# A change to a kernel

A Trainium2 kernel in raw Bass. Each change is traced through the code before it is run; then its result is given, and at the end why.

## The reference

~~~python
import numpy as np
import jax
import jax.numpy as jnp
def _softmax(x, axis=-1):
    return jax.nn.softmax(x, axis=axis)
def _gelu(x):
    return jax.nn.gelu(x, approximate=True)
def _silu(x):
    return jax.nn.silu(x)
def _sigmoid(x):
    return jax.nn.sigmoid(x)
def _layernorm(x, axis=-1, eps=1e-05):
    m = jnp.mean(x, axis=axis, keepdims=True)
    v = jnp.var(x, axis=axis, keepdims=True)
    return (x - m) / jnp.sqrt(v + eps)
def _scatter_add(tgt, idx, src, axis=0):
    return tgt.at[idx].add(src)
def _segment_sum(src, seg, n):
    return jax.ops.segment_sum(src, seg, n)
kernel_name = 'mk_adj_resnorm_d1_adj_r2_907d80'
def setup_inputs(seed: int=0):
    np.random.seed(seed)
    _w = jnp.asarray
    def _rec_inputs():
        import jax
        import jax.numpy as jnp
        _gk = jax.random.key(seed)
        x = -0.000929 + 1 * jax.random.normal(jax.random.fold_in(_gk, 1), (8192, 64), jnp.float32)
        _w = (1.0 + jnp.arange(8192, dtype=jnp.float32)) ** (-0.5)
        _w = _w / _w.mean()
        _pij = jnp.clip(0.000244141 * _w[:, None] * _w[None, :], 0.0, 1.0)
        _a = jax.random.uniform(jax.random.fold_in(_gk, 2), (8192, 8192)) < _pij
        _a = jnp.logical_or(_a, jnp.eye(8192, dtype=bool))
        _af = _a.astype(jnp.float32)
        _af = _af * jax.random.uniform(jax.random.fold_in(_gk, 3), (8192, 8192), jnp.float32, 0.05, 1)
        adj = _af
        return (x, adj)
    x, adj = _rec_inputs()
    def _L0_gnn_setup():
        import jax, jax.numpy as jnp
        import numpy as np
        P_DROP = 0.1
        key = jax.random.key(seed)
        k1, k2, k3 = jax.random.split(key, 3)
        N, D = (8192, 64)
        x = jax.random.normal(k1, (N, D), dtype=jnp.float32)
        adj = jax.random.uniform(k2, (N, N), dtype=jnp.float32)
        u = jax.random.uniform(k3, (N, D), dtype=jnp.float32)
        return {'x': x, 'adj': adj, 'u': u}
    _L0_gnn_all = _L0_gnn_setup()
    _L0_gnn_in = {k: v for k, v in _L0_gnn_all.items() if k in ('u',)}
    del _L0_gnn_all
    return {'x': x, 'adj': adj, 'L0_gnn_u': _L0_gnn_in['u']}
def reference(x, adj, L0_gnn_u):
    import jax
    import jax.numpy as jnp
    def _L0_gnn_ref(x, adj, u):
        import jax, jax.numpy as jnp
        import numpy as np
        P_DROP = 0.1
        keep = (u >= P_DROP).astype(x.dtype)
        x_drop = x * keep / (1.0 - P_DROP)
        return jnp.matmul(adj, x_drop)
    x = _layernorm(x + _L0_gnn_ref(x, adj, L0_gnn_u), axis=-1)
    return x
_drawn_inputs = setup_inputs
def setup_inputs(seed=0):
    import zlib
    import numpy as np
    out = dict(_drawn_inputs(seed))
    spreads = {}
    factors = {}
    for name, (base, spread) in spreads.items():
        noise = np.random.default_rng([zlib.crc32(name.encode()), seed]).standard_normal(out[name].shape)
        drawn = base * np.exp(spread * noise) if base else spread * noise
        out[name] = jnp.asarray(drawn.astype(out[name].dtype))
    for name, factor in factors.items():
        out[name] = (out[name] * factor).astype(out[name].dtype)
    return out
~~~

## The kernel

This version passes the check below.

~~~python
import concourse.bass as bass
from concourse import mybir
from contextlib import ExitStack
N = 8192
D = 64
P = 128
NB = N // P
COLS = 512
CHUNKS = N // COLS
J = COLS // P
SLOTS = 16
PB = NB // SLOTS
NARROW = 2
LAST_J = J // NARROW
LAST_COLS = LAST_J * P
LAST_PB = PB * COLS // LAST_COLS
LAST_SLOTS = NB // LAST_PB
TAIL_PARTS = (4, 4)
FINAL = CHUNKS - 2 + NARROW
XQ = 4
XB = NB // XQ
P_DROP = 0.1
EPS = 1e-5
def graph_layernorm(nc, x, adj, adj_last, u, out):
    fp32 = mybir.dt.float32
    ALU = mybir.AluOpType
    ACT = mybir.ActivationFunctionType
    AX_X = mybir.AxisListType.X
    ctx = ExitStack()
    with ctx:
        def sb(name, shape):
            return ctx.enter_context(nc.sbuf_tensor(name, shape, fp32))
        def pb(name, shape):
            return ctx.enter_context(nc.psum_tensor(name, shape, fp32))
        def sem(name):
            return ctx.enter_context(nc.semaphore(name))
        pieces = [sb(f"piece{s}", [P, PB, COLS]) for s in range(SLOTS)]
        x_sb = sb("x_sb", [P, NB, D])
        u_sb = sb("u_sb", [P, NB, D])
        xdrop = sb("xdrop", [P, NB, D])
        node_sum = sb("node_sum", [P, 2, NB])
        fold = sb("fold", [P, D])
        eps = sb("eps", [P, 1])
        sums_T = sb("sums_T", [P, 2, COLS])
        y = sb("y", [P, 2, J, D])
        squares = sb("squares", [P, J, D])
        square_sum = sb("square_sum", [P, J])
        std = sb("std", [P, J])
        rstd = sb("rstd", [P, J])
        rows = sb("rows", [P, 2, J, D])
        acc = [pb(f"acc{i}", [P, COLS]) for i in range(2)]
        folded = [pb(f"folded{i}", [P, J, D]) for i in range(2)]
        last_parts = [(sum(TAIL_PARTS[:n]), TAIL_PARTS[n]) for n in range(len(TAIL_PARTS))]
        narrow = [piece[:, :, :].rearrange("p b i -> p (b i)").rearrange("p (b i) -> p b i", i=LAST_COLS)
                  for piece in pieces]
        part_in = [sem(f"part_in{n}") for n in range(len(TAIL_PARTS))]
        piece_in = [sem(f"piece_in{s}") for s in range(SLOTS)]
        x_in = [sem(f"x_in{q}") for q in range(XQ)]
        piece_used = sem("piece_used")
        sums_copied = sem("sums_copied")
        folded_ready = sem("folded_ready")
        y_ready = sem("y_ready")
        dropped = sem("dropped")
        fold_zero = sem("fold_zero")
        fold_half = sem("fold_half")
        fold_ready = sem("fold_ready")
        eps_ready = sem("eps_ready")
        masked = sem("masked")
        node_sum_ready = sem("node_sum_ready")
        x_centred = sem("x_centred")
        squares_ready = sem("squares_ready")
        var_ready = sem("var_ready")
        std_ready = sem("std_ready")
        rstd_ready = sem("rstd_ready")
        rows_ready = sem("rows_ready")
        stored = [sem(f"stored{i}") for i in range(2)]
        block = ctx.enter_context(nc.Block())
        @block.sync
        def _(sp):
            def load(c, s):
                sp.dma_start(pieces[s][:, :, :], adj[c * SLOTS + s, :, :, :]).then_inc(piece_in[s], 16)
            for s in range(SLOTS):
                load(0, s)
            with sp.Fori(1, CHUNKS - 1) as c:
                for s in range(SLOTS):
                    sp.wait_ge(piece_used, c * SLOTS + (s + 1 - SLOTS))
                    load(c, s)
            for s in range(SLOTS):
                sp.wait_ge(piece_used, (CHUNKS - 2) * SLOTS + s + 1)
                if s < SLOTS - 1:
                    sp.dma_start(narrow[s], adj_last[s, :, :, :]).then_inc(piece_in[s], 16)
                else:
                    for n, (b, size) in enumerate(last_parts):
                        sp.dma_start(narrow[s][:, b:b + size, :],
                                     adj_last[s, :, b:b + size, :]).then_inc(part_in[n], 16)
        @block.gpsimd
        def _(pool):
            nc.gpsimd.memset(eps[:, :], EPS).then_inc(eps_ready, 1)
            nc.gpsimd.memset(fold[:, :], 0.0).then_inc(fold_zero, 1)
            pool.wait_ge(fold_zero, 1)
            nc.gpsimd.affine_select(out=fold[:, :], in_=fold[:, :], compare_op=ALU.not_equal, fill=1.0, base=0,
                                    pattern=[[-1, D]], channel_multiplier=1).then_inc(fold_half, 1)
            pool.wait_ge(fold_half, 1)
            nc.gpsimd.affine_select(out=fold[:, :], in_=fold[:, :], compare_op=ALU.not_equal, fill=1.0, base=-D,
                                    pattern=[[-1, D]], channel_multiplier=1).then_inc(fold_ready, 1)
        @block.tensor
        def _(pe):
            def products(i, piece, k0, blocks, cols):
                for b in range(blocks):
                    k = k0 + b
                    h = b % 2
                    last = nc.tensor.matmul(acc[i][D * h:D * h + D, 0:cols], xdrop[:, k, :], piece[:, b, :],
                                            start=(k < 2), stop=(k >= NB - 2))
                last.then_inc(piece_used, 1)
            def multiply(c, i, s):
                pe.wait_ge(piece_in[s], c * 16 + 16)
                products(i, pieces[s], s * PB, PB, COLS)
            def fold_rows(c, i, nj=J):
                pe.wait_ge(sums_copied, c + 1)
                for j in range(nj):
                    last = nc.tensor.matmul(folded[i][:, j, :], sums_T[:, i, j * P:j * P + P], fold[:, :],
                                            start=True, stop=True)
                last.then_inc(folded_ready, 1)
            def wide(c, i):
                multiply(c, i, 0)
                fold_rows(c - 1, 1 - i)
                for s in range(1, SLOTS):
                    multiply(c, i, s)
            for s in range(SLOTS):
                if s % (SLOTS // XQ) == 0:
                    pe.wait_ge(dropped, s // (SLOTS // XQ) + 1)
                multiply(0, 0, s)
            pe.wait_ge(fold_ready, 1)
            wide(1, 1)
            with pe.Fori(1, (CHUNKS - 2) // 2) as t:
                for i in range(2):
                    c = t * 2 + i
                    pe.wait_ge(sums_copied, c - 1)
                    wide(c, i)
            pe.wait_ge(sums_copied, CHUNKS - 3)
            wide(CHUNKS - 2, 0)
            for m in range(NARROW):
                c = CHUNKS - 1 + m
                i = c % 2
                pe.wait_ge(sums_copied, c - 1)
                for n in range(LAST_SLOTS):
                    s = m * LAST_SLOTS + n
                    if s < SLOTS - 1:
                        pe.wait_ge(piece_in[s], 16 * CHUNKS)
                        products(i, narrow[s], n * LAST_PB, LAST_PB, LAST_COLS)
                    else:
                        for part, (b, size) in enumerate(last_parts):
                            pe.wait_ge(part_in[part], 16)
                            products(i, narrow[s][:, b:b + size, :], n * LAST_PB + b, size, LAST_COLS)
                    if n == 0:
                        fold_rows(c - 1, 1 - i, nj=LAST_J if m else J)
            fold_rows(FINAL, FINAL % 2, nj=LAST_J)
        @block.scalar
        def _(act):
            for q in range(XQ):
                for dst, src in ((x_sb, x), (u_sb, u)):
                    act.dma_start(dst[:, q * XB:q * XB + XB, :], src[:, q * XB:q * XB + XB, :]).then_inc(x_in[q], 16)
            act.wait_ge(eps_ready, 1)
            def step(c, i, used, block0, again=True, nj=J):
                act.wait_ge(piece_used, used)
                if again:
                    act.wait_ge(folded_ready, c - 1)
                nc.scalar.copy(sums_T[:, i, 0:nj * P], acc[i][:, 0:nj * P]).then_inc(sums_copied, 1)
                act.wait_ge(var_ready, c + 1)
                nc.scalar.activation(std[:, 0:nj], square_sum[:, 0:nj], ACT.Sqrt, bias=eps[:, :],
                                     scale=1.0 / D).then_inc(std_ready, 1)
                act.wait_ge(rows_ready, c + 1)
                act.dma_start(out[:, bass.ds(block0, nj), :], rows[:, i, 0:nj, :]).then_inc(stored[i], 16)
            def wide(c, i, again=True):
                step(c, i, c * SLOTS + SLOTS, c * J, again)
            wide(0, 0, again=False)
            wide(1, 1, again=False)
            with act.Fori(1, (CHUNKS - 2) // 2) as t:
                for i in range(2):
                    wide(t * 2 + i, i)
            wide(CHUNKS - 2, 0)
            for m in range(NARROW):
                c = CHUNKS - 1 + m
                used = (CHUNKS - 1) * SLOTS + (m + 1) * LAST_SLOTS
                if c == FINAL:
                    used += len(TAIL_PARTS) - 1
                step(c, c % 2, used, NB - J + m * LAST_J, nj=LAST_J)
            for i in range(2):
                act.wait_ge(stored[i], 16 * ((FINAL + 2 - i) // 2))
        @block.vector
        def _(dve):
            def quarter(q):
                return slice(q * XB, q * XB + XB)
            def centre(out, in_, q, which, ready):
                n = which * XQ + q + 1
                nc.vector.reduce_sum(node_sum[:, which, quarter(q)], in_[:, quarter(q), :],
                                     AX_X).then_inc(node_sum_ready, 1)
                dve.wait_ge(node_sum_ready, n)
                sums = node_sum[:, which, quarter(q)].unsqueeze(2).to_broadcast([P, XB, D])
                nc.vector.scalar_tensor_tensor(out=out[:, quarter(q), :], in0=sums, scalar=-1.0 / D,
                                               in1=in_[:, quarter(q), :], op0=ALU.mult,
                                               op1=ALU.add).then_inc(ready, 1)
            for q in range(XQ):
                dve.wait_ge(x_in[q], 32)
                nc.vector.scalar_tensor_tensor(out=u_sb[:, quarter(q), :], in0=u_sb[:, quarter(q), :], scalar=P_DROP,
                                               in1=x_sb[:, quarter(q), :], op0=ALU.is_ge,
                                               op1=ALU.mult).then_inc(masked, 1)
                dve.wait_ge(masked, q + 1)
                centre(xdrop, u_sb, q, 0, dropped)
            for q in range(XQ):
                centre(x_sb, x_sb, q, 1, x_centred)
            dve.wait_ge(x_centred, XQ)
            def normalise(c, i, block0, stores=None, nj=J):
                def per_row(v):
                    return v[:, 0:nj].unsqueeze(2).to_broadcast([P, nj, D])
                dve.wait_ge(folded_ready, c + 1)
                nc.vector.scalar_tensor_tensor(out=y[:, i, 0:nj, :], in0=folded[i][:, 0:nj, :],
                                               scalar=1.0 / (1.0 - P_DROP), in1=x_sb[:, bass.ds(block0, nj), :],
                                               op0=ALU.mult, op1=ALU.add).then_inc(y_ready, 1)
                dve.wait_ge(y_ready, c + 1)
                nc.vector.tensor_tensor(squares[:, 0:nj, :], y[:, i, 0:nj, :], y[:, i, 0:nj, :],
                                        ALU.mult).then_inc(squares_ready, 1)
                dve.wait_ge(squares_ready, c + 1)
                nc.vector.reduce_sum(square_sum[:, 0:nj], squares[:, 0:nj, :], AX_X).then_inc(var_ready, 1)
                dve.wait_ge(std_ready, c + 1)
                nc.vector.reciprocal(rstd[:, 0:nj], std[:, 0:nj]).then_inc(rstd_ready, 1)
                if stores is not None:
                    dve.wait_ge(stored[i], stores)
                dve.wait_ge(rstd_ready, c + 1)
                nc.vector.tensor_tensor(rows[:, i, 0:nj, :], y[:, i, 0:nj, :], per_row(rstd),
                                        ALU.mult).then_inc(rows_ready, 1)
                dve.wait_ge(rows_ready, c + 1)
            normalise(0, 0, 0)
            normalise(1, 1, J)
            with dve.Fori(1, (CHUNKS - 2) // 2) as t:
                for i in range(2):
                    c = t * 2 + i
                    normalise(c, i, c * J, stores=t * 16)
            normalise(CHUNKS - 2, 0, (CHUNKS - 2) * J, stores=16 * ((CHUNKS - 2) // 2))
            for m in range(NARROW):
                c = CHUNKS - 1 + m
                normalise(c, c % 2, NB - J + m * LAST_J, stores=16 * (c // 2), nj=LAST_J)
def kernel(x, adj, L0_gnn_u):
    import numpy as np
    import concourse.bacc as bacc
    from concourse.bass_utils import run_bass_kernel_spmd
    nc = bacc.Bacc("TRN2", target_bir_lowering=False, num_devices=1)
    fp32 = mybir.dt.float32
    a = np.asarray(adj).reshape(P, CHUNKS, J, P, SLOTS, PB)[:, :CHUNKS - 1].transpose(1, 4, 3, 5, 2, 0)
    z = np.asarray(adj).reshape(P, CHUNKS, NARROW, LAST_J, P, LAST_SLOTS, LAST_PB)[:, -1].transpose(1, 4, 3, 5, 2, 0)
    arrays = {
        "x": np.ascontiguousarray(x).reshape(P, NB, D),
        "adj": np.ascontiguousarray(a).reshape((CHUNKS - 1) * SLOTS, P, PB, COLS),
        "adj_last": np.ascontiguousarray(z).reshape(SLOTS, P, LAST_PB, LAST_COLS),
        "u": np.ascontiguousarray(L0_gnn_u).reshape(P, NB, D),
    }
    args = [nc.dram_tensor(n, v.shape, fp32, kind="ExternalInput").ap() for n, v in arrays.items()]
    out = nc.dram_tensor("out", (P, NB, D), fp32, kind="ExternalOutput").ap()
    graph_layernorm(nc, *args, out)
    r = run_bass_kernel_spmd(nc, [arrays], core_ids=[0])
    return r.results[0]["out"].reshape(N, D)
~~~

## The check

Each version is built for the chip and then run in the instruction-level simulator with its race detector on. The run must end, and the outputs must be finite and agree with the reference within bounds. A version can fail by a data race, a semaphore race, a deadlock, NaN or inf, wrong values, a read of memory that it has not written, or a refusal by the build. The simulator fills memory that was never written with NaN and refuses most reads of bytes that still belong to an earlier tile.

## Change 1, to the kernel above

~~~diff
--- before.py
+++ after.py
@@ -8,19 +8,19 @@
 COLS = 512
 CHUNKS = N // COLS
 J = COLS // P
-SLOTS = 16
+SLOTS = 4
 PB = NB // SLOTS
 NARROW = 2
 LAST_J = J // NARROW
 LAST_COLS = LAST_J * P
 LAST_PB = PB * COLS // LAST_COLS
 LAST_SLOTS = NB // LAST_PB
-TAIL_PARTS = (4, 4)
 FINAL = CHUNKS - 2 + NARROW
-XQ = 4
-XB = NB // XQ
+GROUP = 4
 P_DROP = 0.1
+KEEP = 1.0 - P_DROP
 EPS = 1e-5
+PARTS = ((26, 6), (15, 17), (14, 11, 7), (2, 8, 6, 5, 4, 3, 2, 2))
 def graph_layernorm(nc, x, adj, adj_last, u, out):
     fp32 = mybir.dt.float32
     ALU = mybir.AluOpType
@@ -36,47 +36,61 @@
             return ctx.enter_context(nc.semaphore(name))
         pieces = [sb(f"piece{s}", [P, PB, COLS]) for s in range(SLOTS)]
         x_sb = sb("x_sb", [P, NB, D])
-        u_sb = sb("u_sb", [P, NB, D])
         xdrop = sb("xdrop", [P, NB, D])
+        rows = sb("rows", [P, NB, D])
         node_sum = sb("node_sum", [P, 2, NB])
         fold = sb("fold", [P, D])
+        lift = sb("lift", [P, P])
         eps = sb("eps", [P, 1])
+        eps_lifted = sb("eps_lifted", [P, 1])
         sums_T = sb("sums_T", [P, 2, COLS])
-        y = sb("y", [P, 2, J, D])
+        y = sb("y", [P, J, D])
         squares = sb("squares", [P, J, D])
         square_sum = sb("square_sum", [P, J])
+        stats = sb("stats", [P, 6])
+        moments = sb("moments", [P, LAST_J, 2])
         std = sb("std", [P, J])
         rstd = sb("rstd", [P, J])
-        rows = sb("rows", [P, 2, J, D])
         acc = [pb(f"acc{i}", [P, COLS]) for i in range(2)]
         folded = [pb(f"folded{i}", [P, J, D]) for i in range(2)]
-        last_parts = [(sum(TAIL_PARTS[:n]), TAIL_PARTS[n]) for n in range(len(TAIL_PARTS))]
+        lifted = pb("lifted", [P, LAST_J, COLS])
         narrow = [piece[:, :, :].rearrange("p b i -> p (b i)").rearrange("p (b i) -> p b i", i=LAST_COLS)
                   for piece in pieces]
-        part_in = [sem(f"part_in{n}") for n in range(len(TAIL_PARTS))]
+        parts = [(s, sum(sizes[:n]), size) for s, sizes in enumerate(PARTS) for n, size in enumerate(sizes)]
         piece_in = [sem(f"piece_in{s}") for s in range(SLOTS)]
-        x_in = [sem(f"x_in{q}") for q in range(XQ)]
+        part_in = [sem(f"part_in{n}") for n in range(len(parts))]
+        x_in = sem("x_in")
+        u_in = sem("u_in")
         piece_used = sem("piece_used")
+        narrow_done = sem("narrow_done")
         sums_copied = sem("sums_copied")
+        half_copied = sem("half_copied")
         folded_ready = sem("folded_ready")
         y_ready = sem("y_ready")
         dropped = sem("dropped")
         fold_zero = sem("fold_zero")
         fold_half = sem("fold_half")
         fold_ready = sem("fold_ready")
+        lift_zero = sem("lift_zero")
+        lift_ready = sem("lift_ready")
         eps_ready = sem("eps_ready")
         masked = sem("masked")
         node_sum_ready = sem("node_sum_ready")
         x_centred = sem("x_centred")
         squares_ready = sem("squares_ready")
         var_ready = sem("var_ready")
+        last_stats = sem("last_stats")
+        last_var0 = sem("last_var0")
+        last_var1 = sem("last_var1")
         std_ready = sem("std_ready")
         rstd_ready = sem("rstd_ready")
         rows_ready = sem("rows_ready")
-        stored = [sem(f"stored{i}") for i in range(2)]
+        stored = sem("stored")
         block = ctx.enter_context(nc.Block())
         @block.sync
         def _(sp):
+            sp.dma_start(x_sb[:, :, :], x[:, :, :]).then_inc(x_in, 16)
+            sp.dma_start(xdrop[:, :, :], u[:, :, :]).then_inc(u_in, 16)
             def load(c, s):
                 sp.dma_start(pieces[s][:, :, :], adj[c * SLOTS + s, :, :, :]).then_inc(piece_in[s], 16)
             for s in range(SLOTS):
@@ -85,17 +99,14 @@
                 for s in range(SLOTS):
                     sp.wait_ge(piece_used, c * SLOTS + (s + 1 - SLOTS))
                     load(c, s)
-            for s in range(SLOTS):
-                sp.wait_ge(piece_used, (CHUNKS - 2) * SLOTS + s + 1)
-                if s < SLOTS - 1:
-                    sp.dma_start(narrow[s], adj_last[s, :, :, :]).then_inc(piece_in[s], 16)
-                else:
-                    for n, (b, size) in enumerate(last_parts):
-                        sp.dma_start(narrow[s][:, b:b + size, :],
-                                     adj_last[s, :, b:b + size, :]).then_inc(part_in[n], 16)
+            for n, (s, b, size) in enumerate(parts):
+                if b == 0:
+                    sp.wait_ge(piece_used, (CHUNKS - 2) * SLOTS + s + 1)
+                sp.dma_start(narrow[s][:, b:b + size, :], adj_last[s, :, b:b + size, :]).then_inc(part_in[n], 16)
         @block.gpsimd
         def _(pool):
             nc.gpsimd.memset(eps[:, :], EPS).then_inc(eps_ready, 1)
+            nc.gpsimd.memset(eps_lifted[:, :], EPS * KEEP * KEEP).then_inc(eps_ready, 1)
             nc.gpsimd.memset(fold[:, :], 0.0).then_inc(fold_zero, 1)
             pool.wait_ge(fold_zero, 1)
             nc.gpsimd.affine_select(out=fold[:, :], in_=fold[:, :], compare_op=ALU.not_equal, fill=1.0, base=0,
@@ -103,18 +114,22 @@
             pool.wait_ge(fold_half, 1)
             nc.gpsimd.affine_select(out=fold[:, :], in_=fold[:, :], compare_op=ALU.not_equal, fill=1.0, base=-D,
                                     pattern=[[-1, D]], channel_multiplier=1).then_inc(fold_ready, 1)
+            nc.gpsimd.memset(lift[:, :], 0.0).then_inc(lift_zero, 1)
+            pool.wait_ge(lift_zero, 1)
+            nc.gpsimd.affine_select(out=lift[:, :], in_=lift[:, :], compare_op=ALU.not_equal, fill=KEEP, base=0,
+                                    pattern=[[-1, P]], channel_multiplier=1).then_inc(lift_ready, 1)
         @block.tensor
         def _(pe):
             def products(i, piece, k0, blocks, cols):
                 for b in range(blocks):
                     k = k0 + b
-                    h = b % 2
+                    h = k % 2
                     last = nc.tensor.matmul(acc[i][D * h:D * h + D, 0:cols], xdrop[:, k, :], piece[:, b, :],
                                             start=(k < 2), stop=(k >= NB - 2))
-                last.then_inc(piece_used, 1)
+                return last
             def multiply(c, i, s):
                 pe.wait_ge(piece_in[s], c * 16 + 16)
-                products(i, pieces[s], s * PB, PB, COLS)
+                products(i, pieces[s], s * PB, PB, COLS).then_inc(piece_used, 1)
             def fold_rows(c, i, nj=J):
                 pe.wait_ge(sums_copied, c + 1)
                 for j in range(nj):
@@ -127,8 +142,7 @@
                 for s in range(1, SLOTS):
                     multiply(c, i, s)
             for s in range(SLOTS):
-                if s % (SLOTS // XQ) == 0:
-                    pe.wait_ge(dropped, s // (SLOTS // XQ) + 1)
+                pe.wait_ge(dropped, s + 1)
                 multiply(0, 0, s)
             pe.wait_ge(fold_ready, 1)
             wide(1, 1)
@@ -143,91 +157,115 @@
                 c = CHUNKS - 1 + m
                 i = c % 2
                 pe.wait_ge(sums_copied, c - 1)
-                for n in range(LAST_SLOTS):
-                    s = m * LAST_SLOTS + n
-                    if s < SLOTS - 1:
-                        pe.wait_ge(piece_in[s], 16 * CHUNKS)
-                        products(i, narrow[s], n * LAST_PB, LAST_PB, LAST_COLS)
-                    else:
-                        for part, (b, size) in enumerate(last_parts):
-                            pe.wait_ge(part_in[part], 16)
-                            products(i, narrow[s][:, b:b + size, :], n * LAST_PB + b, size, LAST_COLS)
-                    if n == 0:
+                for n, (s, b, size) in enumerate(parts):
+                    if s // LAST_SLOTS != m:
+                        continue
+                    k0 = (s % LAST_SLOTS) * LAST_PB + b
+                    pe.wait_ge(part_in[n], 16)
+                    last = products(i, narrow[s][:, b:b + size, :], k0, size, LAST_COLS)
+                    if k0 + size == NB:
+                        last.then_inc(narrow_done, 1)
+                    if k0 == 0:
                         fold_rows(c - 1, 1 - i, nj=LAST_J if m else J)
-            fold_rows(FINAL, FINAL % 2, nj=LAST_J)
+                        if c == FINAL:
+                            pe.wait_ge(lift_ready, 1)
+                            pe.wait_ge(x_centred, SLOTS)
+                            for j in range(LAST_J):
+                                nc.tensor.matmul(lifted[:, j, 0:D], lift[:, :], x_sb[:, NB - LAST_J + j, :],
+                                                 start=True, stop=False)
+            i = FINAL % 2
+            pe.wait_ge(sums_copied, FINAL + 1)
+            nc.tensor.matmul(lifted[:, 0, 0:D], sums_T[:, i, 0:P], fold[:, :],
+                             start=False, stop=True).then_inc(folded_ready, 1)
+            pe.wait_ge(half_copied, 1)
+            nc.tensor.matmul(lifted[:, 1, 0:D], sums_T[:, i, P:2 * P], fold[:, :],
+                             start=False, stop=True).then_inc(folded_ready, 1)
         @block.scalar
         def _(act):
-            for q in range(XQ):
-                for dst, src in ((x_sb, x), (u_sb, u)):
-                    act.dma_start(dst[:, q * XB:q * XB + XB, :], src[:, q * XB:q * XB + XB, :]).then_inc(x_in[q], 16)
-            act.wait_ge(eps_ready, 1)
-            def step(c, i, used, block0, again=True, nj=J):
-                act.wait_ge(piece_used, used)
-                if again:
-                    act.wait_ge(folded_ready, c - 1)
-                nc.scalar.copy(sums_T[:, i, 0:nj * P], acc[i][:, 0:nj * P]).then_inc(sums_copied, 1)
+            act.wait_ge(eps_ready, 2)
+            def spread(c, nj=J):
                 act.wait_ge(var_ready, c + 1)
                 nc.scalar.activation(std[:, 0:nj], square_sum[:, 0:nj], ACT.Sqrt, bias=eps[:, :],
                                      scale=1.0 / D).then_inc(std_ready, 1)
+            def wide(c, i, again=True):
+                act.wait_ge(piece_used, c * SLOTS + SLOTS)
+                if again:
+                    act.wait_ge(folded_ready, c - 1)
+                nc.scalar.copy(sums_T[:, i, :], acc[i][:, :]).then_inc(sums_copied, 1)
+                spread(c)
+            def store(c, first, blocks):
                 act.wait_ge(rows_ready, c + 1)
-                act.dma_start(out[:, bass.ds(block0, nj), :], rows[:, i, 0:nj, :]).then_inc(stored[i], 16)
-            def wide(c, i, again=True):
-                step(c, i, c * SLOTS + SLOTS, c * J, again)
+                act.dma_start(out[:, bass.ds(first, blocks), :], rows[:, bass.ds(first, blocks), :]).then_inc(stored, 16)
             wide(0, 0, again=False)
             wide(1, 1, again=False)
-            with act.Fori(1, (CHUNKS - 2) // 2) as t:
-                for i in range(2):
-                    wide(t * 2 + i, i)
-            wide(CHUNKS - 2, 0)
-            for m in range(NARROW):
-                c = CHUNKS - 1 + m
-                used = (CHUNKS - 1) * SLOTS + (m + 1) * LAST_SLOTS
-                if c == FINAL:
-                    used += len(TAIL_PARTS) - 1
-                step(c, c % 2, used, NB - J + m * LAST_J, nj=LAST_J)
-            for i in range(2):
-                act.wait_ge(stored[i], 16 * ((FINAL + 2 - i) // 2))
+            wide(2, 0)
+            wide(3, 1)
+            store(3, 0, GROUP * J)
+            with act.Fori(1, CHUNKS // GROUP - 1) as g:
+                for n in range(GROUP):
+                    wide(g * GROUP + n, n % 2)
+                store(g * GROUP + (GROUP - 1), g * (GROUP * J), GROUP * J)
+            for n in range(GROUP - 1):
+                wide(CHUNKS - GROUP + n, n % 2)
+            act.wait_ge(narrow_done, 1)
+            act.wait_ge(folded_ready, CHUNKS - 2)
+            nc.scalar.copy(sums_T[:, 1, 0:LAST_COLS], acc[1][:, 0:LAST_COLS]).then_inc(sums_copied, 1)
+            spread(CHUNKS - 1, LAST_J)
+            store(CHUNKS - 1, NB - GROUP * J, GROUP * J - LAST_J)
+            i = FINAL % 2
+            act.wait_ge(narrow_done, 2)
+            act.wait_ge(folded_ready, FINAL - 1)
+            nc.scalar.copy(sums_T[:, i, 0:P], acc[i][:, 0:P]).then_inc(sums_copied, 1)
+            nc.scalar.copy(sums_T[:, i, P:2 * P], acc[i][:, P:2 * P]).then_inc(half_copied, 1)
+            act.wait_ge(folded_ready, FINAL + 1)
+            nc.scalar.activation(squares[:, 0, :], lifted[:, 0, 0:D], ACT.Square, scale=D ** -0.5,
+                                 accum_out=moments[:, 0, 1:2]).then_inc(last_var0, 1)
+            act.wait_ge(last_var0, 1)
+            act.wait_ge(last_var1, 1)
+            nc.scalar.activation(std[:, 0:LAST_J], moments[:, :, 1], ACT.Sqrt,
+                                 bias=eps_lifted[:, :]).then_inc(std_ready, 1)
+            store(FINAL, NB - LAST_J, LAST_J)
+            act.wait_ge(stored, 16 * (CHUNKS // GROUP + 1))
         @block.vector
         def _(dve):
             def quarter(q):
-                return slice(q * XB, q * XB + XB)
+                return slice(q * PB, q * PB + PB)
             def centre(out, in_, q, which, ready):
-                n = which * XQ + q + 1
+                n = which * SLOTS + q + 1
                 nc.vector.reduce_sum(node_sum[:, which, quarter(q)], in_[:, quarter(q), :],
                                      AX_X).then_inc(node_sum_ready, 1)
                 dve.wait_ge(node_sum_ready, n)
-                sums = node_sum[:, which, quarter(q)].unsqueeze(2).to_broadcast([P, XB, D])
+                sums = node_sum[:, which, quarter(q)].unsqueeze(2).to_broadcast([P, PB, D])
                 nc.vector.scalar_tensor_tensor(out=out[:, quarter(q), :], in0=sums, scalar=-1.0 / D,
                                                in1=in_[:, quarter(q), :], op0=ALU.mult,
                                                op1=ALU.add).then_inc(ready, 1)
-            for q in range(XQ):
-                dve.wait_ge(x_in[q], 32)
-                nc.vector.scalar_tensor_tensor(out=u_sb[:, quarter(q), :], in0=u_sb[:, quarter(q), :], scalar=P_DROP,
+            dve.wait_ge(x_in, 16)
+            dve.wait_ge(u_in, 16)
+            for q in range(SLOTS):
+                nc.vector.scalar_tensor_tensor(out=xdrop[:, quarter(q), :], in0=xdrop[:, quarter(q), :], scalar=P_DROP,
                                                in1=x_sb[:, quarter(q), :], op0=ALU.is_ge,
                                                op1=ALU.mult).then_inc(masked, 1)
                 dve.wait_ge(masked, q + 1)
-                centre(xdrop, u_sb, q, 0, dropped)
-            for q in range(XQ):
+                centre(xdrop, xdrop, q, 0, dropped)
+            for q in range(SLOTS):
                 centre(x_sb, x_sb, q, 1, x_centred)
-            dve.wait_ge(x_centred, XQ)
-            def normalise(c, i, block0, stores=None, nj=J):
-                def per_row(v):
-                    return v[:, 0:nj].unsqueeze(2).to_broadcast([P, nj, D])
+            dve.wait_ge(x_centred, SLOTS)
+            def per_row(v, nj):
+                return v[:, 0:nj].unsqueeze(2).to_broadcast([P, nj, D])
+            def normalise(c, i, block0, nj=J):
                 dve.wait_ge(folded_ready, c + 1)
-                nc.vector.scalar_tensor_tensor(out=y[:, i, 0:nj, :], in0=folded[i][:, 0:nj, :],
-                                               scalar=1.0 / (1.0 - P_DROP), in1=x_sb[:, bass.ds(block0, nj), :],
+                nc.vector.scalar_tensor_tensor(out=y[:, 0:nj, :], in0=folded[i][:, 0:nj, :],
+                                               scalar=1.0 / KEEP, in1=x_sb[:, bass.ds(block0, nj), :],
                                                op0=ALU.mult, op1=ALU.add).then_inc(y_ready, 1)
                 dve.wait_ge(y_ready, c + 1)
-                nc.vector.tensor_tensor(squares[:, 0:nj, :], y[:, i, 0:nj, :], y[:, i, 0:nj, :],
+                nc.vector.tensor_tensor(squares[:, 0:nj, :], y[:, 0:nj, :], y[:, 0:nj, :],
                                         ALU.mult).then_inc(squares_ready, 1)
                 dve.wait_ge(squares_ready, c + 1)
                 nc.vector.reduce_sum(square_sum[:, 0:nj], squares[:, 0:nj, :], AX_X).then_inc(var_ready, 1)
                 dve.wait_ge(std_ready, c + 1)
                 nc.vector.reciprocal(rstd[:, 0:nj], std[:, 0:nj]).then_inc(rstd_ready, 1)
-                if stores is not None:
-                    dve.wait_ge(stored[i], stores)
                 dve.wait_ge(rstd_ready, c + 1)
-                nc.vector.tensor_tensor(rows[:, i, 0:nj, :], y[:, i, 0:nj, :], per_row(rstd),
+                nc.vector.tensor_tensor(rows[:, bass.ds(block0, nj), :], y[:, 0:nj, :], per_row(rstd, nj),
                                         ALU.mult).then_inc(rows_ready, 1)
                 dve.wait_ge(rows_ready, c + 1)
             normalise(0, 0, 0)
@@ -235,11 +273,18 @@
             with dve.Fori(1, (CHUNKS - 2) // 2) as t:
                 for i in range(2):
                     c = t * 2 + i
-                    normalise(c, i, c * J, stores=t * 16)
-            normalise(CHUNKS - 2, 0, (CHUNKS - 2) * J, stores=16 * ((CHUNKS - 2) // 2))
-            for m in range(NARROW):
-                c = CHUNKS - 1 + m
-                normalise(c, c % 2, NB - J + m * LAST_J, stores=16 * (c // 2), nj=LAST_J)
+                    normalise(c, i, c * J)
+            normalise(CHUNKS - 2, 0, (CHUNKS - 2) * J)
+            normalise(CHUNKS - 1, 1, NB - J, nj=LAST_J)
+            dve.wait_ge(folded_ready, FINAL + 2)
+            nc.vector.bn_stats(stats[:, :], lifted[:, 1, 0:D]).then_inc(last_stats, 1)
+            dve.wait_ge(last_stats, 1)
+            nc.vector.bn_aggr(moments[:, 1, :], stats[:, :]).then_inc(last_var1, 1)
+            dve.wait_ge(std_ready, FINAL + 1)
+            nc.vector.reciprocal(rstd[:, 0:LAST_J], std[:, 0:LAST_J]).then_inc(rstd_ready, 1)
+            dve.wait_ge(rstd_ready, FINAL + 1)
+            nc.vector.tensor_tensor(rows[:, NB - LAST_J:NB, :], lifted[:, :, 0:D], per_row(rstd, LAST_J),
+                                    ALU.mult).then_inc(rows_ready, 1)
 def kernel(x, adj, L0_gnn_u):
     import numpy as np
     import concourse.bacc as bacc
~~~

### Trace

1. Hunks in order.
- Constants: `SLOTS` 4, so PB=16, LAST_PB=32, LAST_SLOTS=2, FINAL=16. `GROUP`, `KEEP` and `PARTS` (15 parts) are new.
- Buffers: `u_sb` is removed, `rows` becomes [P,64,64] and `y` single. New are `lift`, `eps_lifted`, `stats`, `moments`, PSUM `lifted` [P,2,512] and new semaphores. There is one `stored`.
- SP: loads x, loads u into `xdrop`, and loads the tail in parts.
- Pool: `eps_lifted`, then `lift`.
- PE: `h = k % 2`, the `piece_used` increment moves to `multiply`, `narrow_done` is added, and the final fold accumulates into `lifted`.
- ACT: grouped stores, a split last copy, Square with `accum_out`.
- DVE: in-place mask, the `stored` waits are removed, and a `bn_stats`/`bn_aggr` tail is added.

2. Space. Pieces stay at 128 KiB in total, now 4×32 KiB. `x_sb`, `xdrop` and `rows` take 48 KiB, the same as before with `u_sb`. Small tensors add under 8 KiB, which is far from 208 KiB. PSUM: `acc` 2 banks, `folded` 2, `lifted` 4096 bytes or 2 banks. The builder's placement is not printed. If `folded` were packed at 1 KiB each, `lifted` would still start on a bank boundary at 6 KiB, so `lifted[:,0]` and `lifted[:,1]` lie in separate banks.

3. Parts. Each tuple of `PARTS` sums to 32: 26+6, 15+17, 14+11+7, 2+8+6+5+4+3+2+2. For m=0, k0 is 0, 26, 32, 47, and 47+17=64 raises `narrow_done` to 1. For m=1, k0 is 0, 14, 25, 32, 34, 42, 48, 53, 57, 60, 62, and 62+2=64 raises it to 2. Odd starts (47, 25, 53, 57) would break `b % 2`, but `h = k % 2` keeps `start=(k < 2)` at one per half. Host layout `z` yields [2,2,128,32,256], which matches `adj_last[s]`.

4. Piece reuse. `piece_used` counts 60 after chunk 14. In the loop, c=1, s=0 waits for 1 and c=14, s=3 waits for 56, each being the previous chunk's use of the slot. The tail waits `(CHUNKS - 2) * SLOTS + s + 1` = 57..60 at `b == 0`, and later parts of the slot are issued behind that wait. Each part has its own `part_in[n]`, so no count of 16 can be filled by two DMAs.

5. Start. `x_in` and `u_in` each have one DMA. The mask of quarter q is followed by `dve.wait_ge(masked, q + 1)` before the reduce, and `node_sum_ready` comes before the centring. `centre(xdrop, xdrop, ...)` has identical input and output patterns. PE's `pe.wait_ge(dropped, s + 1)` covers blocks 16s..16s+15, exactly what `multiply(0, 0, s)` reads. The in-place centring of `x_sb` follows all four `masked` waits.

6. Single `y`. Is `y` of chunk c+1 written while chunk c still reads it? The last reader is the multiply into `rows`, and `dve.wait_ge(rows_ready, c + 1)` ends `normalise`. That wait closes it.

7. Removed `stored[i]` waits. They guarded reuse of `rows`, and every block is now written once. `store(3, 0, 16)` waits for `rows_ready` 4. The loop g=1,2 waits for 8 and 12, storing blocks 16..47. `store(15, 48, 14)` waits for 16 and covers 48..61, where chunk 15 writes 60..61. `store(16, 62, 2)` waits for 17. The tail write to `rows[62:64]` is disjoint from the in-flight 48..61.

8. Shared `stored`. Five DMAs give 80, and the only wait is `16 * (16 // 4 + 1)` = 80. The Trainium skill, "DMA: Bandwidth & Descriptors", warns that a partial count on a shared semaphore can pass early. This wait is the full total, so every increment is needed.

9. ACT chunks. Chunks are 0..3, 4..11 in the loop, and 12..14 with `n % 2` = c % 2. Copy 15 waits for `narrow_done` 1 and `folded_ready` 14, which is fold(13), the last reader of `sums_T[:,1]`. Is there a cycle? ACT does copy(c), then waits for `var_ready` c+1. PE folds c after `sums_copied` c+1 and needs nothing later from ACT. For c=15 the fold sits behind part k0=0 of m=1, whose load needs only `piece_used` 59. m=1 waits for `sums_copied` 15 before it writes `acc[0]`. No cycle forms.

10. PSUM `folded[i]` rewrite. fold(c) waits for `sums_copied` c+1. ACT passed `var_ready` c earlier, which lies after DVE's read of `folded` for c-1 and c-2. The rewrite is ordered through that chain.

11. `lift` and `lifted`. The select fills KEEP where p−j = 0, giving KEEP·I. The seeds wait for `lift_ready` and `x_centred` 4. Per the Trainium skill, "PSUM — Partial Sum Buffer", a start clears the bits of its whole bank on the quadrants it writes. The two `start=True` seeds target separate banks, and no other start hits them, so the `start=False` folds add. The result is KEEP·x + sum = KEEP·y, with x blocks 62 and 63 matching m=1, j=0,1.

12. Last copies. Copy 16 waits for `narrow_done` 2 and `folded_ready` 15, which is fold(14), the last reader of `sums_T[:,0]`. PE waits for `sums_copied` 17 and then `half_copied` 1, raising `folded_ready` to 17 and 18. The second copy writes columns 128..255 while PE reads 0..127.

13. Square on ACT. It waits for `folded_ready` 17 and reads bank `lifted[:,0]` while PE may write `lifted[:,1]`, another bank. It writes `squares[:,0]`, whose last DVE read raised `var_ready` 16, which `spread(15)` waited for. The value is Σ(v/8)² = mean v². This is the variance because both addends are centred. The Trainium skill does not say how the builder initialises `accum_out`.

14. DVE tail. `bn_stats` waits for `folded_ready` 18 and reads the second bank, so it is apart from ACT's read. `bn_aggr` waits for `last_stats` and writes `moments[:,1,0:2]`. Taking index 1 as the variance follows the code's use, since the Trainium skill does not say the layout. `moments[:,0,0]` is never written, and the strided `moments[:, :, 1]` never reads it.

15. Last Sqrt. It waits for `last_var0` and `last_var1` on its own queue. Does it overwrite `std` under reciprocal(15)? `store(15)` waited for `rows_ready` 16 earlier, which orders it. sqrt(KEEP²·var + KEEP²·eps) = KEEP·std, so KEEP cancels. `eps_ready` is waited at its total of 2. The final multiply reads both banks after `std_ready` 17, which follows the Square, and it has one PSUM input. The `rstd` rewrite follows `rows_ready` 16.

16. Weighing. The counts agree: `sums_copied` 17, `folded_ready` 18, `std_ready` 17, `rows_ready` 17, `stored` 80. No race, cycle or unwritten read was found in the printed lines. The riskiest new access is ACT's read of `lifted[:, 0, 0:D]` while PE writes `lifted[:, 1, 0:D]`. It is closed by `lifted = pb("lifted", [P, LAST_J, COLS])` giving a bank per j, together with `act.wait_ge(folded_ready, FINAL + 1)`. Residual doubt lies in the builder's handling of `accum_out` and `bn_aggr`. The version is expected to pass.

Verdict before the run: it passes the check (chance of passing: 85 in 100).

### Result

The version passed the check. It also gave the right result on a Trainium2 chip.

## Why change 1 passed

A near version failed with a data race:

~~~text
PsumBankConflict: PSUM bank conflict (core 0): DVE READ(acc0) and the earlier Activation READ(acc0) both use PSUM bank 0, partitions 0-31, and nothing orders them: the earlier instruction is Activation instruction #37 and engine DVE is only synchronized with Activation instructions through #35.
Prior Instruction I-804 : ACT TensorCopy wait:S[folded_ready]>=15 out=[dt.float32@sums_T_set:[[1024, 128], [1, 128]]] in=[dt.float32@acc0_set:[[512, 128], [1, 128]]]  update:S[sums_copied]++1
Current Instruction I-951 : DVE TensorCopy wait:S[folded_ready]>=15 out=[dt.float32@sums_T_set+128:[[1024, 128], [1, 128]]] in=[dt.float32@acc0_set+128:[[512, 128], [1, 128]]]  update:S[half_copied]++1
~~~

From that version to this one:

~~~diff
--- before.py
+++ after.py
@@ -217,4 +217,5 @@
             act.wait_ge(folded_ready, FINAL - 1)
             nc.scalar.copy(sums_T[:, i, 0:P], acc[i][:, 0:P]).then_inc(sums_copied, 1)
+            nc.scalar.copy(sums_T[:, i, P:2 * P], acc[i][:, P:2 * P]).then_inc(half_copied, 1)
             act.wait_ge(folded_ready, FINAL + 1)
             nc.scalar.activation(squares[:, 0, :], lifted[:, 0, 0:D], ACT.Square, scale=D ** -0.5,
@@ -276,8 +277,4 @@
             normalise(CHUNKS - 2, 0, (CHUNKS - 2) * J)
             normalise(CHUNKS - 1, 1, NB - J, nj=LAST_J)
-            i = FINAL % 2
-            dve.wait_ge(narrow_done, 2)
-            dve.wait_ge(folded_ready, FINAL - 1)
-            nc.vector.tensor_copy(sums_T[:, i, P:2 * P], acc[i][:, P:2 * P]).then_inc(half_copied, 1)
             dve.wait_ge(folded_ready, FINAL + 2)
             nc.vector.bn_stats(stats[:, :], lifted[:, 1, 0:D]).then_inc(last_stats, 1)
~~~

The tightest place is the tail, where the last copy out of `acc[0]` is split so that the first fold into `lifted` can start early. Both halves, columns 0..127 and 128..255, lie in one bank. They are safe because both are ScalarE instructions: `nc.scalar.copy(sums_T[:, i, P:2 * P], acc[i][:, P:2 * P]).then_inc(half_copied, 1)` follows the first copy behind the same `narrow_done` 2 and `folded_ready` 15 waits, so only one engine reads that bank.

The near version issued the second half as `nc.vector.tensor_copy`. It waited for `narrow_done` and `folded_ready`, but not for `sums_copied` 17. The message names the pair: I-804, the ACT copy of `acc0`, and I-951, the DVE copy at `acc0_set+128`, both in PSUM bank 0 with nothing ordering them.

The deciding rule comes from the Trainium skill, "PSUM — Partial Sum Buffer", and the message agrees with it: two engines touching one bank × quadrant at once collide, even read against read and on disjoint columns. That page reports wrong data for colliding readers on trn2. The near version on a chip: not run.

The same rule is one reason for giving `lifted` a bank per j, letting the Square and `bn_stats` overlap; the two `start=True` seeds of step 11 need separate banks as well. The original passing kernel read `acc[i]` with one ScalarE copy only.

The trace in hindsight. The forecast was right. Steps 2, 11 and 13 decided it, with one bank for each half of `lifted`, and step 12 with the waits on the split copy. Step 3 is false where it says that the odd starts would break `b % 2`: blocks 0 and 1 open one half each under either rule, because the first part of each m starts at 0 and has at least two blocks, and `fold` adds the two halves, so the sum does not depend on which half a block goes to. Step 12 checked the SBUF columns of the split copy but did not state that both reads of `acc[0]` share a bank and are safe because one engine issues them, which is where the near version broke. Step 2 rested on unprinted placement, step 13 on the unstated start value of `accum_out`, and step 14 on a guess at the `bn_aggr` layout. The right result on the chip settles the last two for these inputs.

To carry over. When a PSUM evacuation is split into halves, check which engine issues each half: two engines reading disjoint columns of one bank × quadrant need a semaphore between them, as do any two engines there.
